# Synchronisation of the running-max and decay stage in the attention rounds of a raw Bass GNN kernel

A Trainium2 kernel in raw Bass, reviewed for correctness before it was run.

## The reference

~~~python
import numpy as np
import jax
import jax.numpy as jnp
def _softmax(x, axis=-1):
    return jax.nn.softmax(x, axis=axis)
def _gelu(x):
    return jax.nn.gelu(x, approximate=True)
def _silu(x):
    return jax.nn.silu(x)
def _sigmoid(x):
    return jax.nn.sigmoid(x)
def _layernorm(x, axis=-1, eps=1e-05):
    m = jnp.mean(x, axis=axis, keepdims=True)
    v = jnp.var(x, axis=axis, keepdims=True)
    return (x - m) / jnp.sqrt(v + eps)
def _scatter_add(tgt, idx, src, axis=0):
    return tgt.at[idx].add(src)
def _segment_sum(src, seg, n):
    return jax.ops.segment_sum(src, seg, n)
kernel_name = 'mk_gnn_resnorm_d4_gnn_r32_ef7bf1'
def setup_inputs(seed: int=0):
    np.random.seed(seed)
    _w = jnp.asarray
    def _rec_inputs():
        import jax
        import jax.numpy as jnp
        _gk = jax.random.key(seed)
        x = -0.000202 + 1 * jax.random.normal(jax.random.fold_in(_gk, 1), (3125, 64), jnp.float32)
        _s = jax.random.randint(jax.random.fold_in(_gk, 2), (50000,), 0, 3125, jnp.int32)
        _d = jax.random.randint(jax.random.fold_in(_gk, 3), (50000,), 0, 3125, jnp.int32)
        _loop = jnp.arange(3125, dtype=jnp.int32)
        src = jnp.concatenate([_s, _d, _loop])
        dst = jnp.concatenate([_d, _s, _loop])
        _o = jnp.argsort(dst, stable=True)
        src = src[_o]
        dst = dst[_o]
        edge_attr_32 = 0.000196303 + 1.00016 * jax.random.normal(jax.random.fold_in(_gk, 12), (103125, 32), jnp.float32)
        edge_type_16 = jax.random.randint(jax.random.fold_in(_gk, 14), (103125,), 0, 16, jnp.int32)
        edge_weight1 = jax.random.uniform(jax.random.fold_in(_gk, 15), (103125, 1), jnp.float32, 0.0, 1)
        return (x, src, dst, edge_attr_32, edge_type_16, edge_weight1)
    x, src, dst, edge_attr_32, edge_type_16, edge_weight1 = _rec_inputs()
    def _L0_gnn_setup():
        import jax, jax.numpy as jnp
        import numpy as np
        N_NODES = 3125
        N_EDGES = 50000
        D_FEAT = 64
        key = jax.random.key(seed)
        k1, k2 = jax.random.split(key)
        x = jax.random.normal(k1, (N_NODES, D_FEAT), dtype=jnp.float32)
        edge_index = jax.random.randint(k2, (2, N_EDGES), 0, N_NODES, dtype=jnp.int64)
        return {'x': x, 'edge_index': edge_index}
    _L0_gnn_all = _L0_gnn_setup()
    _L0_gnn_in = {k: v for k, v in _L0_gnn_all.items() if k in ()}
    del _L0_gnn_all
    def _L1_gnn_setup():
        import jax, jax.numpy as jnp
        import numpy as np
        N = 50000
        E = 25000
        D = 64
        H = 64
        DE = 32
        def _transformer_conv(x, src, dst, edge_attr, wq, bq, wk, bk, wv, bv, we, ws, bs, n_nodes):
            q = x @ wq + bq
            k = x @ wk + bk
            v = x @ wv + bv
            e = edge_attr @ we
            ke = k[src] + e
            score = jnp.sum(q[dst] * ke, axis=-1) / jnp.sqrt(jnp.asarray(ke.shape[-1], x.dtype))
            smax = jax.ops.segment_max(score, dst, num_segments=n_nodes)
            a = jnp.exp(score - smax[dst])
            denom = jax.ops.segment_sum(a, dst, num_segments=n_nodes)
            alpha = a / denom[dst]
            msg = alpha[:, None] * (v[src] + e)
            out = jax.ops.segment_sum(msg, dst, num_segments=n_nodes)
            out = out + x @ ws + bs
            return out
        key = jax.random.key(seed)
        ks = jax.random.split(key, 24)
        def g(i, shape, scale):
            return jax.random.normal(ks[i], shape, dtype=jnp.float32) * scale
        inp = {'x': g(0, (N, D), 1.0), 'edge_index': jax.random.randint(ks[1], (2, E), 0, N, dtype=jnp.int64), 'edge_attr': g(2, (E, DE), 1.0), 'q1_w': g(3, (D, H), D ** (-0.5)), 'q1_b': jnp.zeros((H,), jnp.float32), 'k1_w': g(4, (D, H), D ** (-0.5)), 'k1_b': jnp.zeros((H,), jnp.float32), 'v1_w': g(5, (D, H), D ** (-0.5)), 'v1_b': jnp.zeros((H,), jnp.float32), 'e1_w': g(6, (DE, H), DE ** (-0.5)), 's1_w': g(7, (D, H), D ** (-0.5)), 's1_b': jnp.zeros((H,), jnp.float32), 'q2_w': g(8, (H, H), H ** (-0.5)), 'q2_b': jnp.zeros((H,), jnp.float32), 'k2_w': g(9, (H, H), H ** (-0.5)), 'k2_b': jnp.zeros((H,), jnp.float32), 'v2_w': g(10, (H, H), H ** (-0.5)), 'v2_b': jnp.zeros((H,), jnp.float32), 'e2_w': g(11, (DE, H), DE ** (-0.5)), 's2_w': g(12, (H, H), H ** (-0.5)), 's2_b': jnp.zeros((H,), jnp.float32), 'skip_w': g(13, (2 * H, D), (2 * H) ** (-0.5)), 'skip_b': jnp.zeros((D,), jnp.float32)}
        return inp
    _L1_gnn_all = _L1_gnn_setup()
    _L1_gnn_in = {k: v for k, v in _L1_gnn_all.items() if k in ('q1_w', 'q1_b', 'k1_w', 'k1_b', 'v1_w', 'v1_b', 'e1_w', 's1_w', 's1_b', 'q2_w', 'q2_b', 'k2_w', 'k2_b', 'v2_w', 'v2_b', 'e2_w', 's2_w', 's2_b', 'skip_w', 'skip_b')}
    del _L1_gnn_all
    def _L2_gnn_setup():
        import jax, jax.numpy as jnp
        import numpy as np
        N_NODES = 3125
        N_EDGES = 100000
        IN_FEAT = 64
        OUT_FEAT = 64
        NUM_RELS = 16
        key = jax.random.key(seed)
        k1, k2, k3, k4, k5, k6 = jax.random.split(key, 6)
        h = jax.random.normal(k1, (N_NODES, IN_FEAT), dtype=jnp.float32)
        weight = jax.random.normal(k2, (NUM_RELS, IN_FEAT, OUT_FEAT), dtype=jnp.float32) * 0.1
        norm = jax.random.uniform(k3, (N_EDGES, 1), dtype=jnp.float32)
        src = jax.random.randint(k4, (N_EDGES,), 0, N_NODES, dtype=jnp.int32)
        dst = jax.random.randint(k5, (N_EDGES,), 0, N_NODES, dtype=jnp.int32)
        rel_type = jax.random.randint(k6, (N_EDGES,), 0, NUM_RELS, dtype=jnp.int32)
        return {'h': h, 'weight': weight, 'norm': norm, 'src': src, 'dst': dst, 'rel_type': rel_type}
    _L2_gnn_all = _L2_gnn_setup()
    _L2_gnn_in = {k: v for k, v in _L2_gnn_all.items() if k in ('weight',)}
    del _L2_gnn_all
    def _L3_gnn_setup():
        import jax, jax.numpy as jnp
        import numpy as np
        N_NODES = 50000
        N_EDGES = 25000
        FEAT = 64
        N_LAYERS = 3
        def _edgeconv(x, src, dst, W1, b1, W2, b2):
            xi = x[dst]
            xj = x[src]
            m = jnp.concatenate([xi, xj - xi], axis=-1)
            h = jax.nn.relu(m @ W1 + b1)
            h = h @ W2 + b2
            out = jax.ops.segment_max(h, dst, num_segments=x.shape[0])
            return jnp.where(jnp.isfinite(out), out, 0.0)
        key = jax.random.key(seed)
        ks = jax.random.split(key, 6)
        x = jax.random.normal(ks[0], (N_NODES, FEAT), dtype=jnp.float32)
        edge_index = jax.random.randint(ks[1], (2, N_EDGES), 0, N_NODES, dtype=jnp.int64)
        s = 1.0 / np.sqrt(2 * FEAT)
        W1 = jax.random.uniform(ks[2], (N_LAYERS, 2 * FEAT, FEAT), jnp.float32, -s, s)
        b1 = jax.random.uniform(ks[3], (N_LAYERS, FEAT), jnp.float32, -s, s)
        s2 = 1.0 / np.sqrt(FEAT)
        W2 = jax.random.uniform(ks[4], (N_LAYERS, FEAT, FEAT), jnp.float32, -s2, s2)
        b2 = jax.random.uniform(ks[5], (N_LAYERS, FEAT), jnp.float32, -s2, s2)
        return {'x': x, 'edge_index': edge_index, 'W1': W1, 'b1': b1, 'W2': W2, 'b2': b2}
    _L3_gnn_all = _L3_gnn_setup()
    _L3_gnn_in = {k: v for k, v in _L3_gnn_all.items() if k in ('W1', 'b1', 'W2', 'b2')}
    del _L3_gnn_all
    return {'x': x, 'src': src, 'dst': dst, 'edge_attr_32': edge_attr_32, 'edge_type_16': edge_type_16, 'edge_weight1': edge_weight1, 'L1_gnn_q1_w': _L1_gnn_in['q1_w'], 'L1_gnn_q1_b': _L1_gnn_in['q1_b'], 'L1_gnn_k1_w': _L1_gnn_in['k1_w'], 'L1_gnn_k1_b': _L1_gnn_in['k1_b'], 'L1_gnn_v1_w': _L1_gnn_in['v1_w'], 'L1_gnn_v1_b': _L1_gnn_in['v1_b'], 'L1_gnn_e1_w': _L1_gnn_in['e1_w'], 'L1_gnn_s1_w': _L1_gnn_in['s1_w'], 'L1_gnn_s1_b': _L1_gnn_in['s1_b'], 'L1_gnn_q2_w': _L1_gnn_in['q2_w'], 'L1_gnn_q2_b': _L1_gnn_in['q2_b'], 'L1_gnn_k2_w': _L1_gnn_in['k2_w'], 'L1_gnn_k2_b': _L1_gnn_in['k2_b'], 'L1_gnn_v2_w': _L1_gnn_in['v2_w'], 'L1_gnn_v2_b': _L1_gnn_in['v2_b'], 'L1_gnn_e2_w': _L1_gnn_in['e2_w'], 'L1_gnn_s2_w': _L1_gnn_in['s2_w'], 'L1_gnn_s2_b': _L1_gnn_in['s2_b'], 'L1_gnn_skip_w': _L1_gnn_in['skip_w'], 'L1_gnn_skip_b': _L1_gnn_in['skip_b'], 'L2_gnn_weight': _L2_gnn_in['weight'], 'L3_gnn_W1': _L3_gnn_in['W1'], 'L3_gnn_b1': _L3_gnn_in['b1'], 'L3_gnn_W2': _L3_gnn_in['W2'], 'L3_gnn_b2': _L3_gnn_in['b2']}
def reference(x, src, dst, edge_attr_32, edge_type_16, edge_weight1, L1_gnn_q1_w, L1_gnn_q1_b, L1_gnn_k1_w, L1_gnn_k1_b, L1_gnn_v1_w, L1_gnn_v1_b, L1_gnn_e1_w, L1_gnn_s1_w, L1_gnn_s1_b, L1_gnn_q2_w, L1_gnn_q2_b, L1_gnn_k2_w, L1_gnn_k2_b, L1_gnn_v2_w, L1_gnn_v2_b, L1_gnn_e2_w, L1_gnn_s2_w, L1_gnn_s2_b, L1_gnn_skip_w, L1_gnn_skip_b, L2_gnn_weight, L3_gnn_W1, L3_gnn_b1, L3_gnn_W2, L3_gnn_b2):
    import jax
    import jax.numpy as jnp
    def _L0_gnn_ref(x, edge_index):
        import jax, jax.numpy as jnp
        import numpy as np
        N_NODES = 3125
        N_EDGES = 50000
        D_FEAT = 64
        from_, to_ = (edge_index[0], edge_index[1])
        n = x.shape[0]
        deg = jax.ops.segment_sum(jnp.ones_like(to_, dtype=x.dtype), to_, num_segments=n)
        deg_inv = jnp.where(deg > 0, 1.0 / jnp.sqrt(deg), 0.0)
        norm = deg_inv[from_] * deg_inv[to_]
        m_j = norm[:, None] * x[from_]
        out = jax.ops.segment_sum(m_j, to_, num_segments=n)
        return out
    def _L1_gnn_ref(x, edge_index, edge_attr, q1_w, q1_b, k1_w, k1_b, v1_w, v1_b, e1_w, s1_w, s1_b, q2_w, q2_b, k2_w, k2_b, v2_w, v2_b, e2_w, s2_w, s2_b, skip_w, skip_b):
        import jax, jax.numpy as jnp
        import numpy as np
        N = 50000
        E = 25000
        D = 64
        H = 64
        DE = 32
        def _transformer_conv(x, src, dst, edge_attr, wq, bq, wk, bk, wv, bv, we, ws, bs, n_nodes):
            q = x @ wq + bq
            k = x @ wk + bk
            v = x @ wv + bv
            e = edge_attr @ we
            ke = k[src] + e
            score = jnp.sum(q[dst] * ke, axis=-1) / jnp.sqrt(jnp.asarray(ke.shape[-1], x.dtype))
            smax = jax.ops.segment_max(score, dst, num_segments=n_nodes)
            a = jnp.exp(score - smax[dst])
            denom = jax.ops.segment_sum(a, dst, num_segments=n_nodes)
            alpha = a / denom[dst]
            msg = alpha[:, None] * (v[src] + e)
            out = jax.ops.segment_sum(msg, dst, num_segments=n_nodes)
            out = out + x @ ws + bs
            return out
        src, dst = (edge_index[0], edge_index[1])
        n = x.shape[0]
        h1 = jax.nn.relu(_transformer_conv(x, src, dst, edge_attr, q1_w, q1_b, k1_w, k1_b, v1_w, v1_b, e1_w, s1_w, s1_b, n))
        h2 = jax.nn.relu(_transformer_conv(h1, src, dst, edge_attr, q2_w, q2_b, k2_w, k2_b, v2_w, v2_b, e2_w, s2_w, s2_b, n))
        skip_xs = jnp.concatenate([h1, h2], axis=-1)
        return jax.nn.relu(skip_xs @ skip_w + skip_b)
    def _L2_gnn_ref(h, weight, norm, src, dst, rel_type):
        import jax, jax.numpy as jnp
        import numpy as np
        N_NODES = 3125
        N_EDGES = 100000
        IN_FEAT = 64
        OUT_FEAT = 64
        NUM_RELS = 16
        n_nodes = h.shape[0]
        transformed = jnp.einsum('nd,rdo->nro', h, weight)
        msg = transformed[src, rel_type] * norm
        agg = jax.ops.segment_sum(msg, dst, num_segments=n_nodes)
        return jax.nn.relu(agg)
    def _L3_gnn_ref(x, edge_index, W1, b1, W2, b2):
        import jax, jax.numpy as jnp
        import numpy as np
        N_NODES = 50000
        N_EDGES = 25000
        FEAT = 64
        N_LAYERS = 3
        def _edgeconv(x, src, dst, W1, b1, W2, b2):
            xi = x[dst]
            xj = x[src]
            m = jnp.concatenate([xi, xj - xi], axis=-1)
            h = jax.nn.relu(m @ W1 + b1)
            h = h @ W2 + b2
            out = jax.ops.segment_max(h, dst, num_segments=x.shape[0])
            return jnp.where(jnp.isfinite(out), out, 0.0)
        src, dst = (edge_index[0], edge_index[1])
        for l in range(N_LAYERS):
            x = _edgeconv(x, src, dst, W1[l], b1[l], W2[l], b2[l])
            x = jax.nn.relu(x)
        return x
    edge_index = jnp.stack([src, dst])
    x = _layernorm(x + _L0_gnn_ref(x, edge_index), axis=-1)
    x = _layernorm(x + _L1_gnn_ref(x, edge_index, edge_attr_32, L1_gnn_q1_w, L1_gnn_q1_b, L1_gnn_k1_w, L1_gnn_k1_b, L1_gnn_v1_w, L1_gnn_v1_b, L1_gnn_e1_w, L1_gnn_s1_w, L1_gnn_s1_b, L1_gnn_q2_w, L1_gnn_q2_b, L1_gnn_k2_w, L1_gnn_k2_b, L1_gnn_v2_w, L1_gnn_v2_b, L1_gnn_e2_w, L1_gnn_s2_w, L1_gnn_s2_b, L1_gnn_skip_w, L1_gnn_skip_b), axis=-1)
    x = _layernorm(x + _L2_gnn_ref(x, L2_gnn_weight, edge_weight1, src, dst, edge_type_16), axis=-1)
    x = _layernorm(x + _L3_gnn_ref(x, edge_index, L3_gnn_W1, L3_gnn_b1, L3_gnn_W2, L3_gnn_b2), axis=-1)
    return x
_drawn_inputs = setup_inputs
def setup_inputs(seed=0):
    import zlib
    import numpy as np
    out = dict(_drawn_inputs(seed))
    spreads = {'L1_gnn_q1_b': (0.0, 0.292),
     'L1_gnn_k1_b': (0.0, 0.8),
     'L1_gnn_v1_b': (0.0, 0.1),
     'L1_gnn_s1_b': (0.0, 0.1),
     'L1_gnn_q2_b': (0.0, 0.506),
     'L1_gnn_k2_b': (0.0, 0.8),
     'L1_gnn_v2_b': (0.0, 0.1),
     'L1_gnn_s2_b': (0.0, 0.1),
     'L1_gnn_skip_b': (0.0, 0.1)}
    factors = {'L3_gnn_W1': 4.581, 'L3_gnn_b1': 4.916}
    for name, (base, spread) in spreads.items():
        noise = np.random.default_rng([zlib.crc32(name.encode()), seed]).standard_normal(out[name].shape)
        drawn = base * np.exp(spread * noise) if base else spread * noise
        out[name] = jnp.asarray(drawn.astype(out[name].dtype))
    for name, factor in factors.items():
        out[name] = (out[name] * factor).astype(out[name].dtype)
    return out
~~~

## The kernel before

This version passed the check below.

Parts that the change does not touch are left out, as marked.

~~~python
from contextlib import ExitStack
import numpy as np
import concourse.bass as bass
from concourse import mybir
N, D, E, DE, R = 3125, 64, 103125, 32, 16
P = 128
TC = 4
EC = TC * P
C = -(-E // EC)
T = C * TC
EP = T * P
NB = -(-N // P)
NP = NB * P
NT = NP + P
GB = 4
GROUPS = [(b, min(GB, NB - b)) for b in range(0, NB, GB)]
G = len(GROUPS)
KA = D + DE + 1
U = 4
V = 2
BIG = 1e38
EPS = 1e-5
def gnn_kernel(nc, src, typ, wgt, dst_row, dst_prev, dst_tile, first, edge_t, x, W, out):
    f32, i32, bf16, f8 = mybir.dt.float32, mybir.dt.int32, mybir.dt.bfloat16, mybir.dt.float8e4
    u8 = mybir.dt.uint8
    ALU, ACT, AX = mybir.AluOpType, mybir.ActivationFunctionType, mybir.AxisListType
    SUM, ATT, REL, MAX = "sum", "att", "rel", "max"
    ROUNDS = [SUM, ATT, ATT, REL, MAX, MAX, MAX]
    NR = len(ROUNDS)
    def dram(name, shape, dt):
        return nc.dram_tensor(name, shape, dt).ap()
# ... lines 32 to 37 left out
    with ctx:
        def sb(name, shape, dt=f32):
            return ctx.enter_context(nc.sbuf_tensor(name, shape, dt))
        def sem(name):
            return ctx.enter_context(nc.semaphore(name))
        ps = ctx.enter_context(nc.psum_tensor("ps", [P, 8, EC], f32))
# ... lines 44 to 112 left out
        TURNED, QUERY, SCORE, BACK = range(4)
# ... lines 114 to 123 left out
        LN = ["sum", "mean", "centred", "square", "var", "rstd", "norm"]
        SPLIT_D, SPLIT_A = ["rest", "low"], ["high", "middle"]
        STEPS = {
# ... lines 127 to 143 left out
        class Round:
            def __init__(self, r, kind):
# ... lines 146 to 161 left out
                if kind == ATT:
# ... lines 163 to 168 left out
                    self.diff_ready = shared("diff_ready", C)
                    self.before_ready = shared("before_ready", C)
                    self.ddecay_ready = shared("ddecay_ready", C)
                    self.exp_ready = shared("exp_ready", C)
# ... lines 173 to 185 left out
        N_LOADS = 3 + 3 + 1 + 2 * (2 + 3 + 3 + 2) + 3 + 1 + 3 + 2
        PRE_POOL = 13
# ... lines 188 to 225 left out
        N_LOADS = 6 + 2 * 10 + 3 + 1 + 5
        PRE_POOL = 13
# ... lines 228 to 593 left out
        def _(act):
# ... lines 595 to 604 left out
            for q in rounds:
# ... lines 606 to 612 left out
                    src_idx = rel_i if k == REL else src_i
                    nc.scalar.activation(idx[:, s, :], src_idx[:, cols(c, TC)], ACT.Copy).then_inc(q.idx_ready.sem, 1)
                def penalty(c, s, n):
                    wait(act, (q.in_ready[s], 16 * (TC + 1) * (n + 1)),
                         (q.before_ready if k == ATT else q.st_ready, c - V + 1))
                    nc.scalar.activation(pen[0:kw, s % V, :], sel[0:kw, s, EC:], ACT.Copy, scale=BIG, bias=-BIG)\
                        .then_inc(q.pen_ready.sem, 1)
                def states_out(c, s, n):
                    wait(act, (q.back, c + 1), (q.st_stored[s], 16 * n))
                    nc.scalar.activation(hb[:, s, 0:TC * kw], bank(BACK, s)[:, 0:TC * kw], ACT.Copy)\
                        .then_inc(q.hb_ready.sem, 1)
                def exponentials(c, s, n):
                    wait(act, (q.diff_ready, c + 1))
                    nc.scalar.activation(diff[:, s % V, :], diff[:, s % V, :], ACT.Exp).then_inc(q.exp_ready.sem, 1)
                    wait(act, (q.ddecay_ready, c + 1))
                    nc.scalar.activation(decay[:, s % V, :], decay[:, s % V, :], ACT.Exp).then_inc(q.decay_ready.sem, 1)
                def features(c, s, n):
                    if k == ATT:
                        wait(act, (q.turned, c + 1), (q.msg_ready, c - U + 1))
                        nc.scalar.activation(xe[0:D, s, :], bank(TURNED, s)[0:D, :], ACT.Copy)\
                            .then_inc(q.xe_ready.sem, 1)
                    else:
                        wait(act, (q.turned, c + 1), (q.lifted, c - U + 1))
                        nc.scalar.activation(xe[0:D, s, :], bank(TURNED, s)[0:D, :], ACT.Relu,
                                             bias=b1[:, q.r - 4:q.r - 3]).then_inc(q.relu_ready.sem, 1)
                if k == ATT:
                    chunks(act, (U, features), (0, indices), (U, penalty), (U + 2, exponentials),
                           (U + 3, states_out))
                elif k == MAX:
                    chunks(act, (U, features), (0, indices), (U, penalty), (U + 2, states_out))
                else:
                    chunks(act, (0, indices), (U + 1, states_out))
                node_act(act, q)
        @block.tensor
        def _(pe):
            pe.wait_ge(pool_pre, PRE_POOL)
            pe.wait_ge(loaded, 16 * N_LOADS)
            for l in range(2):
                nc.tensor.transpose(bank(0, l)[0:D, 0:D + 1], wq[l][:, :], ident[0:D + 1, 0:D + 1]).then_inc(pe_pre, 1)
                nc.tensor.transpose(bank(0, l)[0:D, P:P + KA], wkeb[l][:, :], ident[0:KA, 0:KA]).then_inc(pe_pre, 1)
            pe.wait_ge(act_pre, 4)
            for l in range(2):
                nc.tensor.matmul(bank(1, l)[0:D + 1, 0:KA], wqT[l][:, :], wkebT[l][:, :], start=True, stop=True)\
                    .then_inc(pe_pre, 1)
            pe.wait_ge(dve_pre, PRE_EDGES)
            nc.tensor.matmul(bank(2, 0)[:, 0:NB], shift[:, 0, :], edges_le[:, 1:NB + 1], start=True, stop=False)
            nc.tensor.matmul(bank(2, 0)[:, 0:NB], shift[:, 1, :], edges_le[:, 0:NB], start=False, stop=True)\
                .then_inc(pe_pre, 1)
            for q in rounds:
                k = q.kind
                kw = KA if k == ATT else D
                def turn(c, s, n):
                    made = {REL: [(q.weighted, c + 1)] if k == REL else [],
                            MAX: [(q.in_ready[s], 16 * (TC + 1) * (n + 1))]}.get(k, [])
                    emptied = q.xe_ready if k == ATT else q.relu_ready if k == MAX else q.st_ready
                    wait(pe, (q.rows_ready[s], 64 * (n + 1)), *made, (emptied, c - V + 1))
                    for j in range(TC):
                        o = bank(TURNED, s)[0:D, j * P:(j + 1) * P]
                        last = nc.tensor.matmul(o, rows[:, s, j, :], ident[:, :], is_transpose=True,
                                                start=True, stop=k != MAX)
                        if k == MAX:
                            for i in range(3):
                                last = nc.tensor.matmul(o, win[:, s, j, i * kw:(i + 1) * kw],
                                                        sel[:, s, j * P:(j + 1) * P], start=False, stop=i == 2)
                    last.then_inc(q.turned.sem, 1)
                def query(c, s, n):
                    wait(pe, (q.in_ready[s], 16 * (TC + 1) * (n + 1)), (q.prod_ready, c - V + 1))
                    for j in range(TC):
                        for i in range(3):
                            last = nc.tensor.matmul(bank(QUERY, s)[0:KA, j * P:(j + 1) * P],
                                                    win[:, s, j, i * KA:(i + 1) * KA],
                                                    sel[:, s, j * P:(j + 1) * P], start=i == 0, stop=i == 2)
                    last.then_inc(q.query_ready.sem, 1)
                def score(c, s, n):
                    wait(pe, (q.prod_ready, c + 1), (q.diff_ready, c - V + 1))
                    nc.tensor.matmul(bank(SCORE, s)[0:KA, :], eighth[0:KA, 0:KA], prod[:, s % V, :],
                                     start=True, stop=True).then_inc(q.score_ready.sem, 1)
                def lift(c, s, n):
                    wait(pe, (q.relu_ready, c + 1), (q.st_ready, c - V + 1))
                    nc.tensor.matmul(bank(QUERY, s)[0:D, :], w2[:, q.r - 4, :], xe[0:D, s, :],
                                     start=True, stop=True).then_inc(q.lifted.sem, 1)
                def back(c, s, n):
                    wait(pe, (q.st_ready, c + 1), (q.hb_ready, c - V + 1))
                    for j in range(TC):
                        last = nc.tensor.matmul(bank(BACK, s)[:, j * kw:(j + 1) * kw],
                                                st[0:kw, s % V, j * P:(j + 1) * P], ident[0:kw, 0:kw],
                                                is_transpose=True, start=True, stop=True)
                    last.then_inc(q.back.sem, 1)
                if k == ATT:
                    chunks(pe, (0, turn), (0, query), (1, score), (3, back))
                elif k == MAX:
                    chunks(pe, (0, turn), (1, lift), (2, back))
                else:
                    chunks(pe, (0, turn), (1, back))
                node_pe(pe, q)
        @block.vector
        def _(dve):
            made = [0]
            def pre(ins):
                made[0] += 1
                ins.then_inc(dve_pre, 1)
                dve.wait_ge(dve_pre, made[0])
            dve.wait_ge(pool_pre, PRE_POOL)
            dve.wait_ge(loaded, 16 * N_LOADS)
            pre(nc.vector.tensor_copy(node_id[:, :], iota_i[:, :]))
            pre(nc.vector.tensor_copy(first_f[:, :], first_i[:, :]))
            pre(nc.vector.tensor_scalar(base[:, :], first_f[:, :], node_id[:, 0:1], None, ALU.add))
            for b in range(NB):
                pre(nc.vector.tensor_scalar(mask[:, :], first_f[:, :], node_id[:, b:b + 1], None, ALU.is_le))
                pre(nc.vector.reduce_sum(tiles_le[:, b:b + 1], mask[:, :], axis=AX.X))
            pre(nc.vector.tensor_scalar(tiles_le[:, :], tiles_le[:, :], -1.0, 0.0, ALU.add, ALU.max))
            pre(nc.vector.tensor_copy(tile_i[:, :], tiles_le[:, :]))
            assert made[0] == PRE_TILES
            pre(nc.vector.memset(edges_le[:, 0:1], 0.0))
            pre(nc.vector.tensor_scalar(mask[:, :], src_i[:, :], float(R), None, ALU.mult))
            pre(nc.vector.tensor_tensor(mask[:, :], mask[:, :], rel_i[:, :], ALU.add))
            pre(nc.vector.tensor_copy(rel_i[:, :], mask[:, :]))
            pre(nc.vector.tensor_tensor(w1[:, :, 0:D], w1a[:, :, :], w1[:, :, D:2 * D], ALU.subtract))
            dve.wait_ge(dst_rows_ready, 16 * NB)
            pre(nc.vector.tensor_tensor(agg[:, :, :], dst_rows, node_id[:, :].unsqueeze(2).to_broadcast([P, NB, P]),
                                        ALU.is_le))
            pre(nc.vector.reduce_sum(within[:, :], agg[:, :, :], axis=AX.X))
            pre(nc.vector.scalar_tensor_tensor(edges_le[:, 1:NB + 1], tiles_le[:, :], float(P), within[:, :],
                                               ALU.mult, ALU.add))
            assert made[0] == PRE_EDGES
            pre(nc.vector.tensor_scalar(last_f[:, :], edges_le[:, 1:NB + 1], -1.0, 0.0, ALU.add, ALU.max))
            pre(nc.vector.tensor_copy(last_i[:, :], last_f[:, :]))
            dve.wait_ge(pe_pre, 7)
            pre(nc.vector.tensor_tensor(deg[:, :], edges_le[:, 1:NB + 1], bank(2, 0)[:, 0:NB], ALU.subtract))
            pre(nc.vector.tensor_scalar(deg[:, :], deg[:, :], 1.0, None, ALU.max))
            assert made[0] == PRE_DEG
            dve.wait_ge(act_pre, 7)
            pre(nc.vector.reciprocal(dinv[:, :], deg[:, :]))
            pre(nc.vector.tensor_tensor(zn[:, :, :], xn[:, :, :], dinv[:, :].unsqueeze(2).to_broadcast([P, NB, D]),
                                        ALU.mult))
            assert made[0] == PRE_SCALED
            for q in rounds:
                k = q.kind
                kw = KA if k == ATT else D
                def scan(c, s, d0, d1, op0, op1):
                    wait(dve, (q.back, c - V + 1), (q.st_ready, c))
                    first_one = isinstance(c, int) and c == 0
                    init = (0.0 if op1 == ALU.add else -BIG) if first_one else st[0:kw, (s - 1) % V, EC - 1:EC]
                    nc.vector.tensor_tensor_scan(st[0:kw, s % V, :], d0, d1, init, op0, op1).then_inc(q.st_ready.sem, 1)
                def make_onehots(c, s, n):
                    wait(dve, (q.in_ready[s], 32 * (n + 1)), (q.nodes_ready, c + 1), (sel_stored[s], 16 * n))
                    nc.vector.tensor_tensor(sel[:, s, EC:], dst_b[:, s, :], prev_b[:, s, :], ALU.is_equal,
                                            saturate=False)
                    for j in range(TC):
                        last = nc.vector.tensor_scalar(sel[:, s, j * P:(j + 1) * P], dst_b[:, s, j * P:(j + 1) * P],
                                                       nodes[:, s, j:j + 1], None, ALU.is_equal, saturate=False)
                    last.then_inc(q.sel_made.sem, 1)
                def step_plain(c, s, n):
                    if k == SUM:
                        make_onehots(c, s, n)
                        wait(dve, (q.sel_made, c + 1))
                    if k == REL:
                        wait(dve, (q.rows_ready[s], 64 * (n + 1)))
                        nc.vector.tensor_tensor(rows[:, s, :, :], rows[:, s, :, :],
                                                wgt_sb[:, cols(c, TC)].unsqueeze(2).to_broadcast([P, TC, D]),
                                                ALU.mult).then_inc(q.weighted.sem, 1)
                        wait(dve, (q.in_ready[s], 16 * (n + 1)))
                    if k == MAX:
                        wait(dve, (q.lifted, c + 1), (q.pen_ready, c + 1))
                        scan(c, s, pen[0:D, s % V, :], bank(QUERY, s)[0:D, :], ALU.add, ALU.max)
                    else:
                        wait(dve, (q.turned, c + 1))
                        scan(c, s, sel[0:D, s, EC:], bank(TURNED, s)[0:D, :], ALU.mult, ALU.add)
                def product(c, s, n):
                    wait(dve, (q.query_ready, c + 1),
                         (q.xe_ready, c + 1),
                         (q.edge_ready[s], 16 * (n + 1)),
                         (q.score_ready, c - V + 1))
                    nc.vector.tensor_tensor(prod[:, s % V, :], bank(QUERY, s)[0:KA, :], xe[:, s, :], ALU.mult)\
                        .then_inc(q.prod_ready.sem, 1)
                def accumulate(c, s, n):
                    wait(dve, (q.exp_ready, c + 1), (q.xe_ready, c + 1))
                    nc.vector.tensor_tensor(msg[:, s % V, :], diff[:, s % V, :], xe[:, s, :], ALU.mult)\
                        .then_inc(q.msg_ready.sem, 1)
                    wait(dve, (q.decay_ready, c + 1), (q.msg_ready, c + 1))
                    scan(c, s, decay[:, s % V, :], msg[:, s % V, :], ALU.mult, ALU.add)
                def maxima(c, s, n):
                    v = s % V
                    m = runmax[:, 1 + v * EC:1 + (v + 1) * EC]
                    before = runmax[:, v * EC:(v + 1) * EC]
                    if isinstance(c, int) and c == 0:
                        nc.vector.memset(runmax[:, 0:1], -BIG).then_inc(q.carry_ready.sem, 1)
                        wait(dve, (q.carry_ready, 1))
                    elif v == 0:
                        wait(dve, (q.max_ready, c))
                        nc.vector.tensor_copy(runmax[:, 0:1], runmax[:, V * EC:V * EC + 1]).then_inc(q.carry_ready.sem, 1)
                        wait(dve, (q.carry_ready, n * (U // V) + s // V + 1))
                    wait(dve, (q.max_ready, c), (q.score_ready, c + 1), (q.pen_ready, c + 1))
                    nc.vector.tensor_tensor_scan(m, pen[:, s % V, :], bank(SCORE, s)[0:KA, :], before[:, 0:1],
                                                 ALU.add, ALU.max).then_inc(q.max_ready.sem, 1)
                    wait(dve, (q.max_ready, c + 1), (q.msg_ready, c - V + 1))
                    nc.vector.tensor_tensor(diff[:, s % V, :], bank(SCORE, s)[0:KA, :], m, ALU.subtract)\
                        .then_inc(q.diff_ready.sem, 1)
                    wait(dve, (q.st_ready, c - V + 1))
                    nc.vector.tensor_tensor(decay[:, s % V, :], before, pen[:, s % V, :], ALU.add).then_inc(q.before_ready.sem, 1)
                    wait(dve, (q.before_ready, c + 1))
                    nc.vector.tensor_tensor(decay[:, s % V, :], decay[:, s % V, :], m, ALU.subtract)\
                        .then_inc(q.ddecay_ready.sem, 1)
                if k == ATT:
                    chunks(dve, (0, product), (2, accumulate), (1, maxima))
                else:
                    chunks(dve, (0, step_plain))
                node_dve(dve, q)
_WEIGHTS = ["q1_w", "q1_b", "k1_w", "k1_b", "v1_w", "v1_b", "e1_w", "s1_w", "s1_b", "q2_w", "q2_b", "k2_w",
            "k2_b", "v2_w", "v2_b", "e2_w", "s2_w", "s2_b", "skip_w", "skip_b"]
PRE_TILES = 3 + 2 * NB + 2
PRE_EDGES = PRE_TILES + 5 + 3
PRE_DEG = PRE_EDGES + 4
PRE_SCALED = PRE_DEG + 2
def kernel(**inputs):
    import concourse.bacc as _bacc
    from concourse.bass_utils import run_bass_kernel_spmd as _run
    def padded(a, value):
        a = np.asarray(a).reshape(-1)
        return np.concatenate([a, np.full(EP - E, value, a.dtype)])
    def tiled(a, value):
        return np.ascontiguousarray(padded(a, value).reshape(T, P).T)
    dst = padded(inputs["dst"], N)
    edge = np.asarray(inputs["edge_attr_32"])
    arrays = {
        "src": tiled(inputs["src"], 0),
        "typ": tiled(inputs["edge_type_16"], 0),
        "wgt": tiled(inputs["edge_weight1"], 0),
        "dst_row": dst.reshape(1, EP),
        "dst_prev": np.concatenate([np.full(1, -1, dst.dtype), dst[:-1]]).reshape(1, EP),
        "dst_tile": dst.reshape(T, P),
        "first": np.ascontiguousarray(dst[::P]).reshape(1, T),
        "edge_t": np.ascontiguousarray(np.concatenate([edge, np.zeros((EP - E, DE), edge.dtype)]).T),
        "x": np.ascontiguousarray(inputs["x"]),
    }
    for w in _WEIGHTS:
        arrays[w] = np.ascontiguousarray(inputs[f"L1_gnn_{w}"])
    arrays["rel"] = np.ascontiguousarray(inputs["L2_gnn_weight"])
    for w in ("W1", "W2", "b2"):
        arrays[w] = np.ascontiguousarray(inputs[f"L3_gnn_{w}"])
    arrays["b1"] = np.ascontiguousarray(np.asarray(inputs["L3_gnn_b1"]).T)
    nc = _bacc.Bacc("TRN2", target_bir_lowering=False, num_devices=1)
    aps = {n: nc.dram_tensor(f"in_{n}", a.shape, mybir.dt.from_np(a.dtype), kind="ExternalInput").ap()
           for n, a in arrays.items()}
    out = nc.dram_tensor("out_x", (N, D), mybir.dt.float32, kind="ExternalOutput").ap()
    data = ["src", "typ", "wgt", "dst_row", "dst_prev", "dst_tile", "first", "edge_t", "x"]
    gnn_kernel(nc, *[aps[n] for n in data], {n: a for n, a in aps.items() if n not in data}, out)
    r = _run(nc, [{f"in_{n}": a for n, a in arrays.items()}], core_ids=[0])
    return r.results[0]["out_x"]
~~~

## The change

In each attention round the Vector engine keeps a running segment maximum per chunk and prepares two exponents: `diff` (score minus new maximum) and `decay` (old maximum plus penalty, minus new maximum). ScalarE exponentiates both, and a later scan uses them as an online softmax. The change shortens the Vector engine's chain in `maxima` by issuing the two `decay` instructions back to back on that in-order engine. `before_ready` still tells ScalarE when `pen` may be refilled, and `ddecay_ready` still announces the finished exponent.

~~~diff
--- before.py
+++ after.py
@@ -809,9 +809,8 @@
                     nc.vector.tensor_tensor(diff[:, s % V, :], bank(SCORE, s)[0:KA, :], m, ALU.subtract)\
                         .then_inc(q.diff_ready.sem, 1)
                     wait(dve, (q.st_ready, c - V + 1))
                     nc.vector.tensor_tensor(decay[:, s % V, :], before, pen[:, s % V, :], ALU.add).then_inc(q.before_ready.sem, 1)
-                    wait(dve, (q.before_ready, c + 1))
                     nc.vector.tensor_tensor(decay[:, s % V, :], decay[:, s % V, :], m, ALU.subtract)\
                         .then_inc(q.ddecay_ready.sem, 1)
                 if k == ATT:
                     chunks(dve, (0, product), (2, accumulate), (1, maxima))
~~~

## The check

The check is the build for the chip, then a run in the instruction-level simulator with its race detector on. The run must end, and the outputs must be finite and agree with the reference within bounds. The ways it can end:

A. it passes
B. a data race: two accesses to the same memory (SBUF, PSUM or DRAM) that nothing orders, a PSUM bank conflict among them
C. a semaphore race: a wait that different increments can meet, or an increment or clear that is not ordered with a wait and can change what the wait sees
D. deadlock or hang: instructions wait on each other for ever, whether the build finds the cycle, the simulator stops, or the run times out
E. NaN or inf turns up in an output or on the way
F. wrong values: finite, but they differ from the reference by more than the check allows
G. a read of memory that was never written or still holds another tile's data, or an access out of bounds
H. the build refuses the kernel: no space, an operand or instruction that the hardware rules do not allow, or a check of the builder such as low-precision accumulation
I. the chip stops the program with an error

## The review, before the run

This is raw Bass: no framework adds semaphores, so any `wait` that a dependency needs must be in the code. The change removes one wait and touches no shape, dtype or count.

**`decay`, the place of least trust.** The first instruction writes `decay[:, s % V, :]` from `before` and `pen`. The next one reads the same bytes and writes them back after subtracting `m`. Before the change, `wait(dve, (q.before_ready, c + 1))` stood between them and was met only by the first instruction's completion.

Now nothing stands between them. The nearest earlier wait, `(q.st_ready, c - V + 1)`, is issued before the first write, so it cannot cover that write. The next semaphore event is `ddecay_ready`, which the second instruction raises itself. The overlap is total: KA = 97 partitions by EC = 512 columns. It recurs in each of C = 202 chunks of both ATT rounds, first at chunk 0 of round 1.

**Does one engine's program order suffice?** The Trainium skill's VectorE page says the drain between Vector instructions does not make a same-engine read-after-write safe. It reports stale reads measured on trn2 when no semaphore separates two consecutive instructions.

The rest of the kernel follows that rule:
- `pre` waits on `dve_pre` after every setup instruction.
- `scan` waits on `(q.st_ready, c)` for its own previous carry.
- `accumulate` waits on `(q.msg_ready, c + 1)` for its own product.
- `maxima` waits on `(q.max_ready, c + 1)` before it reads `m`.
- SUM waits on `sel_made` before its scan reads `sel`.

No shown Vector instruction reads another's fresh output without such a wait, except the edited pair. A race detector that follows semaphores should report a read-after-write and a write-after-write on `decay`.

**`decay` elsewhere: safe.** ScalarE waits for `(q.ddecay_ready, c + 1)` before its Exp, and `accumulate` waits for `decay_ready`. Reuse of slot `s % V` is held by `(q.st_ready, c - V + 1)`, since the scan of chunk c - 2 is the last reader.

**`pen`: safe.** Its readers are the max scan and the first `decay` instruction. `before_ready` is still raised by the latter, and `penalty` still waits for `c - V + 1`.

**`runmax`: safe.** For odd c, `before` is columns 512..1023, and chunk c + 1 writes `m` at columns 1..512, so column 512 is shared. The order at tick c + 2 is product, `accumulate(c)`, `maxima(c + 1)`. `accumulate(c)` waits for `decay_ready` at c + 1, which follows `ddecay_ready` and thus both reads. The removed wait was not needed there.

**`diff` and the SCORE bank: safe.** `diff` is guarded by `msg_ready` at `c - V + 1`. The bank is refilled only after `diff_ready` at `c - V + 1`. Neither path used the deleted line.

**Semaphore counts: safe.** `before_ready` still rises once per chunk from one instruction, and its remaining waiter on ScalarE asks for the same values. Removing a wait cannot create a deadlock here, nor a second increment that meets one.

**Memory, build, numerics.** No new address, allocation or operand form appears. Both instructions keep their partitions and dtypes. If execution were sequential the arithmetic would be identical, so wrong values or NaN would appear only if the simulator let the second read see old bytes. The detector should stop the run first, at the first ATT chunk.

The one way to pass is a detector that treats in-order issue on one engine as ordering. The consistent self-waits argue against that.

Chances: A 6, B 90, C 1, D 0.5, E 0.5, F 1, G 0.5, H 0.5, I 0.
Forecast: B.

## The result

The version failed with a data race.

~~~text
RaceCondition: Single-core race (core 0)
READ(decay) without proper synchronization with prior op WRITE(decay) which is DVE instruction #1364, but this READ is only synchronized with DVE instructions through #1362.
Prior Instruction I-13200 : DVE TensorTensor out=[dt.float32@decay_set:[[1024, 97], [1, 512]]] in=[dt.float32@runmax_set:[[1025, 97], [1, 512]], dt.float32@pen_set:[[1024, 97], [1, 512]]] op=AluOpType.add  update:S[before_ready]++1
Current Instruction I-13201 : DVE TensorTensor out=[dt.float32@decay_set:[[1024, 97], [1, 512]]] in=[dt.float32@decay_set:[[1024, 97], [1, 512]], dt.float32@runmax_set+1:[[1025, 97], [1, 512]]] op=AluOpType.subtract  update:S[ddecay_ready]++1
~~~

## Why

The fault is the pair of `decay` instructions at the end of `maxima`. The first, `nc.vector.tensor_tensor(decay[:, s % V, :], before, pen[:, s % V, :], ALU.add)`, writes a whole slot of `decay`. The second, `nc.vector.tensor_tensor(decay[:, s % V, :], decay[:, s % V, :], m, ALU.subtract)`, reads that slot and writes it back. The deleted line `wait(dve, (q.before_ready, c + 1))` was the only wait between them.

The tool names exactly this pair. I-13200 is the add, with output `decay_set` and `update:S[before_ready]++1`. I-13201 is the subtract, with `decay_set` as input and output and `update:S[ddecay_ready]++1`. Both cover 97 partitions (KA = 64 + 32 + 1) by 512 columns (EC = 4 × 128), so the overlap is complete. The add reads `runmax_set` at offset 0 and the subtract reads it at offset 1. That is `before` and `m` for `v = 0`, an even slot. The message does not name the chunk.

The message also gives the state of the ordering. The write is DVE instruction #1364, while the read is "only synchronized with DVE instructions through #1362". In code order, the last four instructions in `maxima` are the max scan, the `diff` subtract, the `decay` add and the `decay` subtract. The latest wait on this chunk's own Vector work is `(q.max_ready, c + 1)`, which the scan raises. If the count takes these instructions alone, the scan is #1362, the `diff` subtract #1363 and the add #1364. The message prints no operands for #1362, so this mapping is an inference, but it fits the numbers.

The remaining wait, `wait(dve, (q.st_ready, c - V + 1))`, comes before the add. It protects the slot from the scan of an older chunk and cannot cover a write that has not been issued. `ddecay_ready` is raised by the reader itself. The race detector did not take program order on the Vector engine as ordering, as the run shows.

`before_ready` kept its other waiter: in `penalty`, ScalarE uses it to know when `pen` is free. The semaphore therefore still looked used and its counts still balanced after the deletion. In the code shown it had served two consumers, and one of them was cut off.

No later version is shown. The smallest repair is to put back `wait(dve, (q.before_ready, c + 1))` between the two instructions. The earlier version differs from this one only by that line and passed the check, so that run supports the repair. It is a cure: the add raises `before_ready` on completion, once per chunk, so a value of `c + 1` means that chunk c's add has finished. The waits on `st_ready`, `max_ready` and `msg_ready` in `maxima` do not cover the add.

The evidence leaves some things open. The message reports the read only. The subtract's write over the add's write has no ordering wait either, but no message about it is shown. The run stopped at the race, so it does not show whether the output values would have been right.

## On a chip

Harm on a chip is possible: the Trainium skill's page "VectorE: DVE Perf Modes" says the drain does not make a same-engine read-after-write safe, and reports stale reads measured on trn2 between consecutive Vector instructions with no semaphore. The measured cases are a `[P,1]` statistic used as a scalar operand and a copy of the tail of a freshly written tile. A full 512-column elementwise read like this one is not among them, so whether this pair would read stale data is not settled.

## The review in hindsight

The review forecast the right case at the right pair. The deciding step was to ask which remaining wait could cover the add: the nearest earlier wait "is issued before the first write, so it cannot cover that write", and then that `ddecay_ready` is raised by the second instruction itself. The survey of the other self-waits, such as `(q.msg_ready, c + 1)` in `accumulate` and `dve_pre` in `pre`, turned a general rule into evidence about this kernel.

Two details went further than the run shows. The review expected a read-after-write and a write-after-write, and the message printed is about the read alone. It also placed the stop at the first ATT chunk; the message fits an even slot but does not name the chunk.

## What to carry to other kernels

When a wait is removed from raw code, list every instruction between the producer and the next reader of the same bytes, including readers on the producer's own engine. Program order on the Vector engine did not count as ordering in this run. A semaphore may serve several consumers: a remaining waiter on another engine, and counts that still balance, do not show that the deleted wait was spare. On the Vector engine, an in-place second step that reads the previous instruction's output needs an explicit drain or a wait that cannot be met before that instruction has completed.
